# A change to a kernel

A Trainium2 kernel in raw Bass. Each change is traced through the code before it is run; then its result is given, and at the end why.

## The inputs

From the reference program:

~~~python
kernel_name = 'mk_adaln_d1_jaxref_r4_0fc955'
~~~

The reference program's inputs, by name, type and shape:

~~~text
L0_attn_x: float32 [2, 2048, 256]
L0_attn_ln_w: float32 [256]
L0_attn_ln_b: float32 [256]
L0_attn_f_W_in: float32 [1024, 256]
L0_attn_f_W_conv: float32 [512, 4]
L0_attn_f_b_conv: float32 [512]
L0_attn_f_W_x: float32 [48, 512]
L0_attn_f_W_dt: float32 [512, 16]
L0_attn_f_b_dt: float32 [512]
L0_attn_f_A_log: float32 [512, 16]
L0_attn_f_D: float32 [512]
L0_attn_f_W_out: float32 [256, 512]
L0_attn_b_W_in: float32 [1024, 256]
L0_attn_b_W_conv: float32 [512, 4]
L0_attn_b_b_conv: float32 [512]
L0_attn_b_W_x: float32 [48, 512]
L0_attn_b_W_dt: float32 [512, 16]
L0_attn_b_b_dt: float32 [512]
L0_attn_b_A_log: float32 [512, 16]
L0_attn_b_D: float32 [512]
L0_attn_b_W_out: float32 [256, 512]
L0_ffn_gate_w: float32 [8, 256]
L0_ffn_w1: float32 [8, 256, 256]
L0_ffn_b1: float32 [8, 256]
L0_ffn_w2: float32 [8, 256, 256]
L0_ffn_b2: float32 [8, 256]
L0_ffn_w3: float32 [8, 256, 256]
L0_ffn_b3: float32 [8, 256]
L0_ffn_sw1: float32 [512, 256]
L0_ffn_sw2: float32 [512, 256]
L0_ffn_sw3: float32 [256, 512]
L0_c: float32 [2, 256]
L0_wmod: float32 [256, 1536]
~~~

## The kernel

This version passes the check below. Parts that the changes do not touch are left out, as marked.

~~~python
from contextlib import ExitStack
import concourse.bass as bass
from concourse import mybir
ALU = mybir.AluOpType
ACT = mybir.ActivationFunctionType
AX_X = mybir.AxisListType.X
F32 = mybir.dt.float32
U32 = mybir.dt.uint32
I32 = mybir.dt.int32
P = 128
BATCH, SEQ, DM = 2, 2048, 256
DI = 2 * DM
DS = 16
DR = DM // 16
TAPS = 4
HALO = TAPS - 1
TB = 512
NBLK = BATCH * SEQ // TB
SEG = SEQ // TB
NT = TB // P
KD = DM // P
NC = DI // P
GN = 4
NG = DS // GN
CH = P // GN
UNITS = NC * GN
STEPS = 2 * NBLK
ALL_UNITS = STEPS * UNITS
RING = 7
DBU = 3
NE = 8
EPS = 1e-5
ROWS = 2 * DS
PAIRS = 2 * BATCH * SEQ
TILES = PAIRS // P + NE
T3 = NBLK * NT
UNROLL = 8
ROW = DM + 1 + BATCH
REGION = BATCH * SEQ + P
SPARE = NE * REGION
TOKENS = BATCH * SEQ
OUT_ROWS = TOKENS + 2 * NE * P
ORDER = [0, 3, 1, 2, 4, 7, 5, 6]
X_LOADS = [0, 1, 2, 2, 3, 3, 3, 3]
LAST = NBLK - 1
LATE = 4
ROUTE = 8
S_G, S_U, S_O = (3, 5), (4, 6), (7, 4)
F_CONST = 15
TAKEN = [n for n in range(NBLK) if n not in (SEG, NBLK - 1)] + [NBLK - 1, SEG]
CONV1_AT, XP2_AT, XP3_AT, CONV2_AT, CONV3_AT = (0, 1), (0, 3), (1, 0), (2, 0), (3, 3)
SILU_X_AT = (4, 3)
OUT_AT = [(4, 1), (5, 0)]
Z_AT = [(5, 2), (6, 1), (6, 3), (7, 1)]
FIRST_Z_AT = [(5, 0), (5, 2), (6, 0), (6, 1)]
SILU_Z_AT = (7, 3)
XDBL_AT = (8, 0)
FIRST_XDBL_AT = (9, 3)
FIRST_DT_AT = [(10, 0), (10, 3), (12, 0), (13, 1)]
DT_AT = [(9, 3), (10, 3), (12, 1), (13, 1)]
# ... lines 61 to 67 stand in the diff
            ("sum", 0, 1), ("x", 1, 0), ("sum", 0, 2), ("x", 1, 1), ("conv", 1, 0)]
    for q in range(STEPS):
        uses += [("conv", q + 1, 1), ("x", q + 1, 2), ("x", q + 1, 3), ("conv", q + 1, 2), ("conv", q + 1, 3)]
        uses += [("out", q - 1, 0), ("out", q - 1, 1)]
        uses += [("z", q, c) for c in range(NC)]
        if q == 0:
            uses += [("dt", 0, 3), ("sum", 0, 3)]
        uses += [("xdbl", q + 1, 0)]
        uses += [("dt", q + 1, 0), ("dt", q + 1, 1), ("sum", q + 1, 0), ("x", q + 2, 0), ("dt", q + 1, 2), ("sum", q + 1, 1)]
        uses += [("x", q + 2, 1), ("dt", q + 1, 3), ("sum", q + 1, 2), ("conv", q + 2, 0), ("sum", q + 1, 3)]
    uses += [("out", STEPS - 1, 0), ("out", STEPS - 1, 1)]
    return {use: n for n, use in enumerate(u for u in uses if 0 <= u[1] < STEPS)}
BANK_USE = bank_uses()
MOD_ORDER = [(0, 0), (1, 0), (0, 1), (0, 2), (1, 1), (1, 2)]
def mod_order(b, j):
    return MOD_ORDER.index((b, j))
def on_pool(U):
    return U % UNITS in POOL_UNITS
def vector_mults(U):
    return U + 1 - pool_mults(U)
def pool_mults(U):
    return len(POOL_UNITS) * (U // UNITS) + sum(u <= U % UNITS for u in POOL_UNITS)
def keeps_state(U):
    return U // UNITS // 2 % SEG < SEG - 1
def seeded(U):
    return U // UNITS // 2 % SEG > 0
def seeded_chunks(G):
    return sum(seeded(GN * g) for g in range(G))
def seeds(U):
    return 2 * sum(seeded(u) for u in range(U + 1))
def first_of(q):
    return 0 if q % 2 == 0 else TB - 1
def states_kept(U):
    return sum(keeps_state(u) for u in range(U + 1))
def mixer_and_experts(nc, A, out):
    with ExitStack() as top:
        sem = lambda name: top.enter_context(nc.semaphore(name))
        dram = lambda name, shape: nc.dram_tensor(name, shape, F32, kind="Internal").ap()
        xnT_dram = dram("xnT_scratch", (NBLK, P, KD * TB))
        t_dram = dram("t_scratch", (NBLK, P, NT * DM))
        bc_dram = dram("bc_scratch", (2, 2, 1, NG, GN, TB))
        dt_dram = dram("dt_scratch", (2, NC, GN, CH, TB))
        dtu_dram = dram("dtu_scratch", (2, CH, TB))
        taps_dram = dram("taps_scratch", (2 * NC, P, TAPS * P))
        slot_dram = dram("slot_scratch", (SPARE + NE * P, ROW))
        trash_dram = dram("trash_scratch", (NE * P, ROW))
        mod_dram = dram("mod_scratch", (P, BATCH * 4 * DM))
        psum = top.enter_context(nc.psum_tensor("psum", [P, 8, TB], F32))
        def pad_to(stack, address):
            if address > nc.sbuf_base:
                stack.enter_context(nc.sbuf_tensor(f"pad{address}", [P, (address - nc.sbuf_base) // 4], F32))
        keep = lambda name, shape, dt=F32: top.enter_context(nc.sbuf_tensor(name, shape, dt))
        ident = keep("ident", [P, P])
        mix = ExitStack()
        sb2 = lambda name, shape, dt=F32: mix.enter_context(nc.sbuf_tensor(name, shape, dt))
        w_x = sb2("w_x", [P, 2, NC, 48])
        w_dt = sb2("w_dt", [48, DI])
        early = nc.sbuf_base
        w_in = sb2("w_in", [P, 2, KD, 2 * DI])
        xnT = sb2("xnT", [P, 2, KD, TB])
        xp = sb2("xp", [P, 2, TB + HALO])
        taps = sb2("taps", [P, 2, TAPS, P])
        b_rep = [sb2("b_rep0", [P, NG, TB]), None]
        c_rep = [sb2("c_rep0", [P, NG, TB]), None]
        xc = sb2("xc", [P, 2, NC, TB])
        with_sums = nc.sbuf_base
        w_out = sb2("w_out", [P, 2, NC, DM])
        neg_a = sb2("neg_a", [P, 2, UNITS, NG])
        b_conv = sb2("b_conv", [P, 2, NC])
        b_dt = sb2("b_dt", [P, 2, NC])
        diag_d = sb2("diag_d", [P, 2, NC, P])
        same = sb2("same", [P, P])
        no_halo = sb2("no_halo", [P, HALO])
        ln_w = sb2("ln_w", [P, KD])
        ln_b = sb2("ln_b", [P, KD])
        halo = sb2("halo", [P, 2, NC, HALO])
        state = sb2("state", [P, 2, UNITS, NG, 1])
        sp_tmp = sb2("sp_tmp", [P, NC, TB])
        t_blk = sp_tmp[:, 0:2, :].rearrange("p a b -> p (a b)")
        x_dbl = sp_tmp[0:48, NC - 1, :]
# ... lines 148 to 188 left out
        before = sb3("before", [P, P])
# ... lines 190 to 277 left out
        same_set = sem("same_set")
# ... lines 279 to 316 left out
        dtu_done = sem("dtu_done")
        u_full = sem("u_full")
# ... lines 319 to 323 left out
        vector_mult_done = sem("vector_mult_done")
# ... lines 325 to 411 left out
        def mult_ready(eng, U):
            if on_pool(U):
                eng.wait_ge(pool_mult_done, pool_mults(U))
            else:
                eng.wait_ge(vector_mult_done, vector_mults(U))
# ... lines 417 to 419 left out
        def b_ready(eng, U):
            eng.wait_ge(b_loaded, 16 * GN * (U // UNITS + 1))
# ... lines 422 to 434 left out
        def _(sp):
# ... lines 436 to 475 left out
            def spread_rows(q):
# ... lines 477 to 484 left out
                if q >= 2:
                    last = UNITS * (q - 1) - 1
# ... lines 487 to 505 left out
                if G >= 2:
                    sp.wait_ge(exp_done, NG * GN * (G - 1))
                for a in range(GN):
                    sp.dma_start(dt_rep[a * CH:(a + 1) * CH, c % 2, :, :],
                                 dt_dram[q % 2, c].rearrange("j d t -> d j t")).then_inc(dt_loaded[c % 2], 16)
            def store_dtu(q, u):
                c, j = divmod(u, GN)
                n = pool_mults(UNITS * q + u)
                sp.wait_ge(dtu_done, NC * q + c + 1)
                if n > 2:
                    sp.wait_ge(dtu_loaded, 16 * GN * (n - 2))
                sp.dma_start(dtu_dram[n % 2], dtu[CH * j:CH * (j + 1), c, :]).then_inc(dtu_stored, 16)
            def load_dtu(q, u):
                n = pool_mults(UNITS * q + u)
                sp.wait_ge(dtu_stored, 16 * n)
                if n > 1:
                    sp.wait_ge(pool_mult_done, n - 1)
                for a in range(GN):
                    sp.dma_start(dtu_rep[a * CH:(a + 1) * CH, 0, :], dtu_dram[n % 2]).then_inc(dtu_loaded, 16)
            def spread_dtu(q, u):
                store_dtu(q, u)
                load_dtu(q, u)
            def load_sum(q):
                if q > 0:
                    sp.wait_ge(t_stored, 16 * q)
                else:
                    for n in range(NBLK):
                        sp.wait_ge(h_stored[n], 16)
                for c in range(2):
                    drained(sp, "sum", min(q + 1, STEPS - 1), c)
                sp.dma_start(t_blk, t_dram[block_of(q)]).then_inc(t_loaded, 16)
            def store_sum(q):
                for b in range(2):
                    drained(sp, "out", q, b)
                sp.dma_start(t_dram[block_of(q)], t_blk).then_inc(t_stored, 16)
            for k in range(6):
                if k == NC:
                    sp.wait_ge(late_taps_built, NC * TAPS)
                    sp.dma_start(taps_dram[NC:2 * NC].rearrange("k p n -> p k n"),
                                 taps_out[:, NC:2 * NC].rearrange("p k t m -> p k (t m)")).then_inc(taps_kept[1], 16)
                    sp.wait_ge(taps_kept[1], 16)
                load_taps(*divmod(k, NC))
            spread_rows(0)
            sp.wait_ge(mod_step, 6)
            sp.dma_start(mod_dram, mod[:, :, 2:6, :]).then_inc(mod_stored, 16)
            spread_dt(0, 0)
            store_dtu(0, POOL_UNITS[0])
            store_dt(0, 1)
            load_dtu(0, POOL_UNITS[0])
            spread(c_rep, 0, 1, c_loaded)
            def keep_tokens(n):
                sp.wait_ge(h_done, NT * (n + 1))
                sp.dma_start(t_dram[ORDER[n]], H[:, ORDER[n] * NT:(ORDER[n] + 1) * NT, :].rearrange("p t d -> p (t d)")
                             ).then_inc(h_stored[n], 16)
            for q in range(STEPS):
                if q == 0:
                    store_dt(0, 2)
                spread_dt(q, 1)
                if q == 0:
                    for n in range(1, LATE):
                        keep_tokens(n)
                    sp.dma_start(xnT_dram[ORDER[1]], xnT[:, 1].rearrange("p k t -> p (k t)")).then_inc(xnT_second, 16)
                    load_taps(1, 2)
                if q == 0:
                    load_taps(1, 3)
                    keep_turned(4)
                    for n in range(LATE, NBLK):
                        keep_tokens(n)
                    keep_turned(5)
                if q > 0:
                    store_dt(q, 3)
                    load_sum(q - 1)
                spread_dtu(q, 7)
                if q == 0:
                    keep_turned(6)
                spread_dt(q, 2)
                if q == 0:
                    keep_turned(LAST)
                if q + 2 < STEPS:
                    load_taps(q + 2, 0)
# ... lines 586 to 597 stand in the diff
                spread_dtu(q, 15)
                if q + 1 < STEPS:
                    store_dt(q + 1, 0)
                    spread_dt(q + 1, 0)
                    store_dt(q + 1, 1)
                    if q + 2 < STEPS:
                        load_taps(q + 2, 2)
                    spread_dtu(q + 1, 3)
                    store_dt(q + 1, 2)
                    if q + 2 < STEPS:
                        load_taps(q + 2, 3)
            load_sum(STEPS - 1)
            filled(sp, "z", STEPS - 1, NC - 1)
            sp.wait_ge(xp_ready, 3 * NC * STEPS)
            sp.wait_ge(prod_done, UNITS * (STEPS - 1))
            sp.wait_ge(chunk_summed, NC * (STEPS - 1))
            sp.wait_ge(mod_stored, 16)
            for dst, name in ((gate, "gate"), (fmod, None)):
                sp.dma_start(dst[:], mod_dram if name is None else A[name]).then_inc(f_gate_loaded, 16)
            def load_block(p):
                n = TAKEN[p]
                if p >= 2:
                    sp.wait_ge(f_x1, 2 * p - 2)
                sp.dma_start(x1[:, n * NT:(n + 1) * NT, :].rearrange("p t d -> p (t d)"), A["x"][n]
                             ).then_inc(f_in[p % 2], 16)
                sp.dma_start(tin[:, p % 2].rearrange("p t d -> p (t d)"), t_dram[n]).then_inc(f_in[p % 2], 16)
            load_block(0)
            load_block(1)
            for dst, name in ((sw1, "sw1"), (sw2, "sw2"), (sw3, "sw3")):
                sp.dma_start(dst[:], A[name]).then_inc(f_sw_loaded, 16)
            load_block(2)
            sp.wait_ge(trash_set, 2)
            for half, dst in enumerate((trash_dram, slot_dram[SPARE:SPARE + NE * P])):
                sp.dma_start(dst.rearrange("(a p) d -> p a d", p=P), trash[:, half * NE:(half + 1) * NE, :]
                             ).then_inc(trash_kept, 16)
            sp.dma_start(out[TOKENS:OUT_ROWS].rearrange("(a p) d -> p a d", p=P), trash[:, :, 0:DM]
                         ).then_inc(trash_kept, 16)
            load_block(3)
            store_sum(STEPS - 1)
            sp.wait_ge(t_stored, 16 * STEPS)
            for dst, name in ((w13, "w13"), (b13, "b13"), (w2, "w2")):
                src = A[name].broadcast_to((P, A[name].shape[1])) if name == "b13" else A[name]
                sp.dma_start(dst[:].rearrange("p a b -> p (a b)"), src).then_inc(f_w_loaded, 16)
            def store_block(p):
                n = TAKEN[p]
                sp.wait_ge(s_x1, 2 * p + 2)
                sp.dma_start(out[n * TB:(n + 1) * TB].rearrange("(p t) d -> p t d", t=NT), x1[:, rows_of(n), :]
                             ).then_inc(f_out, 16)
            for p in range(4, NBLK):
                load_block(p)
                store_block(p - 4)
            store_block(NBLK - 4)
            sp.wait_ge(f_x1, 2 * NBLK)
            sp.dma_start(b2.rearrange("p a b -> p (a b)"), A["b2"].broadcast_to((P, A["b2"].shape[1]))
                         ).then_inc(f_w_loaded, 16)
            store_block(NBLK - 3)
            store_block(NBLK - 2)
            def load_tile(s, r):
                row = nc.sync.value_load(first_row_u[0:1, bass.ds(s, 1)], min_val=0, max_val=SPARE + NE * P - P)
                sp.dma_start(xt[:, r % 4, :], slot_dram[bass.ds(row, P)]).then_inc(xt_loaded[r % 4], 16)
            sp.wait_ge(trash_kept, 48)
            sp.wait_ge(a_tables, 1)
            for e in range(NE):
                row = nc.sync.value_load(end_u[0:1, e:e + 1], min_val=0, max_val=SPARE - P)
                sp.dma_start(slot_dram[bass.ds(row, P)], trash_dram[e * P:(e + 1) * P]).then_inc(trash_kept, 16)
            sp.wait_ge(a_tables, 3)
            for r in range(4):
                sp.wait_ge(scattered[r], 16 * NT * 2 * NBLK // 4)
            sp.wait_ge(trash_kept, 16 * (3 + NE))
            for s in range(4):
                load_tile(s, s)
            store_block(NBLK - 1)
            def tiles(s, r):
                if not (isinstance(s, int) and s + 4 >= TILES):
                    sp.wait_ge(target_kept, s + 1)
                    sp.wait_ge(gate_done, s + 1)
                    wait_apart(sp)
                    load_tile(s + 4, r)
            tile_loop(sp, tiles)
            for r in range(4):
# ... lines 678 to 680 left out
        def _(pool):
# ... lines 682 to 743 left out
            def multiply(U):
# ... lines 745 to 748 left out
                nc.gpsimd.tensor_tensor(dbu[:, U % DBU, :, :], dtu_rep[:].broadcast_to((P, NG, TB)),
                                        b_rep[U // UNITS % 2][:], ALU.mult).then_inc(pool_mult_done, 1)
            def weigh(U):
                q = U // UNITS
                if U % UNITS == 0:
# ... lines 754 to 802 left out
            for T in range(ALL_UNITS):
                q, t = divmod(T, UNITS)
                ahead = q + 1 < STEPS
                if T + 2 < ALL_UNITS and on_pool(T + 2):
                    multiply(T + 2)
                if 0 < T < ALL_UNITS - 1:
                    weigh(T - 1)
                if t == 12 and ahead:
# ... lines 811 to 815 left out
                if t == 14 and ahead:
# ... lines 817 to 860 left out
        def _(act):
# ... lines 862 to 903 left out
                act.wait_ge(w_loaded, 16 * 5)
                nc.scalar.activation(neg_a[:], neg_a[:], ACT.Exp).then_inc(neg_a_done, 1)
                act.wait_ge(neg_a_done, 1)
                nc.scalar.activation(neg_a[:], neg_a[:], ACT.Copy, scale=-1.0).then_inc(neg_a_done, 1)
            normalise(0)
            act.wait_ge(ln_loaded, 32)
            def copy_turned(n, kd):
                act.wait_ge(xnT_full, KD * n + kd + 1)
                if n == 0:
                    bank, free = filled(act, "turn", 0, kd)
                else:
                    bank, free = turn_bank(n, kd), None
                if n >= 4 and kd == 0:
                    act.wait_ge(xnT_stored[n % 2], 16 * (n // 2 - n % 2))
                dst = xnT[:, n, kd, :] if n < 2 else xnT_out[:, n % 2, kd, :]
                nc.scalar.activation(dst, psum[:, bank, :], ACT.Identity, scale=ln_w[:, kd:kd + 1],
                                     bias=ln_b[:, kd:kd + 1]).then_inc(xnT_copied, 1)
                if n == 0:
                    act.wait_ge(xnT_copied, kd + 1)
                    act.sem_inc(free, 1)
            def keep_tokens(n):
                k = ORDER[n]
                act.wait_ge(h_done, NT * (n + 1))
                act.dma_start(t_dram[k], H[:, k * NT:(k + 1) * NT, :].rearrange("p t d -> p (t d)")
                              ).then_inc(h_stored[n], 16)
            def keep_turned(n):
                act.wait_ge(xnT_copied, KD * (n + 1))
                src = xnT[:, n] if n < 2 else xnT_out[:, n % 2]
                act.dma_start(xnT_dram[ORDER[n]], src.rearrange("p k t -> p (k t)")).then_inc(xnT_stored[n % 2], 16)
            def turn_copies(n):
                for kd in range(KD):
                    copy_turned(n, kd)
            def copy_xp(q, c):
                k = NC * q + c
                D = q % 2
                before, body, after = ((slice(0, HALO), slice(HALO, HALO + TB), slice(TB - HALO, TB)) if D == 0 else
                                       (slice(TB, TB + HALO), slice(0, TB), slice(0, HALO)))
                if k >= 2:
                    filled(act, "conv", *divmod(k - 2, NC))
                if q // 2 % SEG == 0:
                    nc.scalar.activation(xp[:, c % 2, before], no_halo[:], ACT.Copy).then_inc(xp_ready, 1)
                else:
                    act.wait_ge(xp_ready, 3 * (k - 2 * NC + 1))
                    nc.scalar.activation(xp[:, c % 2, before], halo[:, D, c, :], ACT.Copy).then_inc(xp_ready, 1)
                bank, free = filled(act, "x", q, c)
                nc.scalar.activation(xp[:, c % 2, body], psum[:, bank, :], ACT.Copy).then_inc(xp_ready, 1)
                act.wait_ge(xp_ready, 3 * k + 2)
                nc.scalar.activation(halo[:, D, c, :], xp[:, c % 2, body][:, after], ACT.Copy).then_inc(xp_ready, 1)
                act.sem_inc(free, 1)
            def copy_z(q, c):
                if c == 0 and q > 0:
                    filled(act, "out", q - 1, 1)
                if c == 0 and q == 0:
                    act.wait_ge(xnT_full, KD * (NBLK - 2))
                bank, free = filled(act, "z", q, c)
                nc.scalar.activation(sz[:, c, :], psum[:, bank, :], ACT.Copy).then_inc(free, 1)
            def copy_out(q, b):
                bank, free = filled(act, "out", q, b)
                nc.scalar.activation(t_blk[:, b * TB:(b + 1) * TB], psum[:, bank, :], ACT.Copy).then_inc(free, 1)
            def silu_z(q):
                for c in (NC - 2, NC - 1):
                    drained(act, "z", q, c)
                nc.scalar.activation(sz[:], sz[:], ACT.Silu).then_inc(sz_done, 1)
            def back_to_exp():
                nc.scalar.preload_act_table_set(EXP_AND_LN)
            def copy_conv(q, c):
                if q >= 2:
                    act.wait_ge(chunk_summed, NC * (q - 2) + c + 1)
                bank, free = filled(act, "conv", q, c)
                nc.scalar.activation(xc[:, q % 2, c, :], psum[:, bank, :], ACT.Identity,
                                     bias=b_conv[:, q % 2, c:c + 1]).then_inc(free, 1)
            def silu_xc(q):
                for c in (NC - 2, NC - 1):
                    drained(act, "conv", q, c)
                nc.scalar.activation(xc[:, q % 2], xc[:, q % 2], ACT.Silu).then_inc(xc_done, 1)
            def copy_x_dbl(q):
                if q > 0:
                    drained(act, "sum", q - 1, NC - 1)
                bank, free = filled(act, "xdbl", q, 0)
                nc.scalar.activation(x_dbl, psum[0:48, bank, :], ACT.Copy).then_inc(free, 1)
# ... lines 984 to 990 stand in the diff
                if c == NC - 1:
                    act.wait_ge(bc_stored, 16 * (q + 1))
                bank, free = filled(act, "dt", q, c)
                nc.scalar.activation(dt[:, c, :], psum[:, bank, :], ACT.Relu,
                                     bias=b_dt[:, q % 2, c:c + 1]).then_inc(sp_relu, 1)
                nc.scalar.activation(sp_tmp[:, c, :], psum[:, bank, :], ACT.Abs,
                                     bias=b_dt[:, q % 2, c:c + 1]).then_inc(free, 1)
                drained(act, "dt", q, c)
                nc.scalar.activation(sp_tmp[:, c, :], sp_tmp[:, c, :], ACT.Exp, scale=-1.0).then_inc(sp_exp, 1)
                act.wait_ge(sp_exp, k + 1)
                nc.scalar.activation(sp_tmp[:, c, :], sp_tmp[:, c, :], ACT.Ln, bias=1.0).then_inc(sp_done, 1)
            def copy_dt(q, c):
                bank, free = filled(act, "sum", q, c)
                nc.scalar.activation(dt[:, c, :], psum[:, bank, :], ACT.Copy).then_inc(free, 1)
            def save_state(U):
                q, u = divmod(U, UNITS)
                last = TB - 1 if q % 2 == 0 else 0
                act.wait_ge(scan_done, NG * (U + 1))
                nc.scalar.activation(state[:, q % 2, u, :, :], hst[:, U % RING, :, last:last + 1], ACT.Copy
                                     ).then_inc(state_saved, 1)
            def decay(U, i):
                q, u = divmod(U, UNITS)
                G, j = divmod(U, GN)
                K = NG * U + i
                if j == 0 and i == 0:
                    act.wait_ge(dt_loaded[G % 2], 16 * GN * (G // 2 + 1))
                if K >= 4:
                    act.wait_ge(scan_done, K - 3)
                kept = slice(0, TB) if i % 2 == q % 2 else (slice(1, TB) if q % 2 == 0 else slice(0, TB - 1))
                nc.scalar.activation(psum[:, PS_A + i, kept], dt_rep[:, G % 2, j, kept], ACT.Exp,
                                     scale=neg_a[:, q % 2, u, i:i + 1]).then_inc(exp_done, 1)
            def no_decay(q, pair):
                K, at = NG * UNITS * q + 2 * pair, first_of(q)
                if K >= 4:
                    act.wait_ge(scan_done, K - 2)
                nc.scalar.activation(psum[:, PS_A + 2 * pair + 1 - q % 2, at:at + 1], no_halo[:, 0:1], ACT.Copy
                                     ).then_inc(no_decay_set, 1)
            def first_decays(G):
                q, c = divmod(G, NC)
                at = first_of(q)
                act.wait_ge(dt_loaded[G % 2], 16 * GN * (G // 2 + 1))
                if seeded_chunks(G) > 0:
                    act.wait_ge(seed_done, 2 * GN * seeded_chunks(G))
                for j in range(GN):
                    nc.scalar.activation(first_decay[:, j, :], neg_a[:, q % 2, GN * c + j, :], ACT.Exp,
                                         scale=dt_rep[:, G % 2, j, at:at + 1]).then_inc(first_decay_done, 1)
            def seed(U, pair):
                q, u = divmod(U, UNITS)
                i, at = 2 * pair + 1 - q % 2, first_of(q)
                act.wait_ge(first_decay_done, GN * (seeded_chunks(U // GN) + 1))
                mult_ready(act, U)
                first = dbu[:, U % DBU, i, at:at + 1]
                nc.scalar.activation(first, first_decay[:, u % GN, i:i + 1], ACT.Identity,
                                     scale=state[:, q % 2, u, i, :], bias=first).then_inc(seed_done, 1)
            act.wait_ge(half_set, 3)
            turn_copies(0)
            for n, (j, half) in enumerate(((1, 0), (2, 1))):
                for b in range(BATCH):
                    nc.scalar.activation(mod_size[:, n, b, :], psum[:, 3 * b + j, half * DM:(half + 1) * DM], ACT.Abs
                                         ).then_inc(mod_copied, 1)
            for c in range(2):
                copy_xp(0, c)
            keep_tokens(0)
            keep_turned(0)
            late_taps()
            copy_conv(0, 0)
            normalise(1)
            copy_conv(0, 1)
            for c in range(2, NC):
                copy_xp(0, c)
            normalise(2)
            copy_conv(0, 2)
            normalise(3)
            copy_conv(0, 3)
            silu_xc(0)
            back_to_exp()
            turn_copies(1)
            copy_x_dbl(0)
            softplus(0, 0)
            normalise(4)
# ... lines 1071 to 1125 left out
            for T in range(ALL_UNITS):
                q, t = divmod(T, UNITS)
                ahead = q + 1 < STEPS
                for n in range(NG):
# ... lines 1130 to 1139 left out
                    if n == 1 and t % GN == GN - 1 and T + 1 < ALL_UNITS and seeded(T + 1):
                        first_decays((T + 1) // GN)
                    first_units(T, n)
                    if q > 0 and ahead:
# ... lines 1144 to 1160 left out
                    if (t, n) == (XDBL_AT if q > 0 else FIRST_XDBL_AT) and ahead:
# ... lines 1162 to 1170 left out
                    if ahead:
# ... lines 1172 to 1182 left out
            act.wait_ge(scan_done, NG * ALL_UNITS)
            act.wait_ge(pool_mult_done, pool_mults(ALL_UNITS - 1))
# ... lines 1185 to 1273 left out
        def _(dve):
# ... lines 1275 to 1311 left out
            def multiply(U):
                dve.wait_ge(u_full, vector_mults(U))
                b_ready(dve, U)
                dbu_free(dve, U)
                nc.vector.tensor_tensor(dbu[:, U % DBU, :, :],
                                        psum[:, PS_U:PS_U + 1, :].broadcast_to((P, NG, TB)),
                                        b_rep[U // UNITS % 2][:], ALU.mult).then_inc(vector_mult_done, 1)
            def scan(U, pair):
                q, u = divmod(U, UNITS)
# ... lines 1321 to 1453 left out
            for T in range(ALL_UNITS):
                q, t = divmod(T, UNITS)
                if T + 1 < ALL_UNITS and not on_pool(T + 1):
# ... lines 1457 to 1478 left out
            dve.wait_ge(scan_done, NG * ALL_UNITS)
            for T in range(ALL_UNITS - 2, ALL_UNITS):
# ... lines 1481 to 1583 left out
        def _(pe):
# ... lines 1585 to 1601 left out
                    elif n > LATE or (n == LATE and kd > 0):
                        pe.wait_ge(xnT_copied, KD * n + kd)
                    elif n < LATE:
                        pe.wait_ge(xnT_copied, KD * (n - 1))
                for tt in range(NT):
                    ins = nc.tensor.transpose(psum[:, bank, tt * P:(tt + 1) * P],
                                              xn[:, n % 4, tt, kd * P:(kd + 1) * P], ident[:])
                ins.then_inc(xnT_full, 1)
                if n == 0:
                    pe.wait_ge(xnT_full, kd + 1)
                    pe.sem_inc(bank_full[kd], 1)
            def turn_block(n):
                for kd in range(KD):
                    turn_xn(n, kd)
            def project_x(q, c):
                if c == 0:
                    if q < 2:
                        pe.wait_ge(xnT_copied, KD * (q + 1))
                        if q == 0:
                            pe.wait_ge(w_in_loaded, 16)
                        else:
                            pe.wait_ge(w_late, 32)
                    else:
                        pe.wait_ge(xnT_loaded[q % 2], 16 * (q // 2))
                bank, full = take_bank(pe, "x", q, c)
                for k in range(KD):
                    ins = nc.tensor.matmul(psum[:, bank, :], w_in[:, q % 2, k, c * P:(c + 1) * P],
                                           xnT[:, q % 2, k, :], start=(k == 0), stop=(k == KD - 1))
                ins.then_inc(full, 1)
            def project_z(q, c):
                bank, full = take_bank(pe, "z", q, c)
                for k in range(KD):
                    ins = nc.tensor.matmul(psum[:, bank, :], w_in[:, q % 2, k, DI + c * P:DI + (c + 1) * P],
                                           xnT[:, q % 2, k, :], start=(k == 0), stop=(k == KD - 1))
                ins.then_inc(full, 1)
            def convolve(q, c):
                k = NC * q + c
                pe.wait_ge(taps_loaded[c % 2], 16 * (k // 2 + 1))
                pe.wait_ge(xp_ready, 3 * k + 2)
                bank, full = take_bank(pe, "conv", q, c)
                for j in range(TAPS):
                    at = j if q % 2 == 0 else HALO - j
                    ins = nc.tensor.matmul(psum[:, bank, :], taps[:, c % 2, j, :], xp[:, c % 2, at:at + TB],
                                           start=(j == 0), stop=(j == TAPS - 1))
                ins.then_inc(full, 1)
            def project_out(q, b):
                if b == 0:
                    if q == 0:
                        pe.wait_ge(w_out_done, 1)
                    pe.wait_ge(t_loaded, 16 * (q + 1))
                    pe.wait_ge(yg_done, NC * (q + 1))
                bank, full = take_bank(pe, "out", q, b)
                nc.tensor.matmul(psum[:, bank, :], ident[:], t_blk[:, b * TB:(b + 1) * TB], start=True, stop=False)
                for half in range(2):
                    tok = slice((2 * b + half) * P, (2 * b + half + 1) * P)
                    for c in range(NC):
                        ins = nc.tensor.matmul(psum[:, bank, half * DM:(half + 1) * DM],
                                               sz[:, c, tok], w_out[:, q % 2, c, :],
                                               start=False, stop=(half == 1 and c == NC - 1))
                ins.then_inc(full, 1)
            def project_xdbl(q):
                pe.wait_ge(xc_done, q + 1)
                bank, full = take_bank(pe, "xdbl", q, 0)
                for c in range(NC):
                    ins = nc.tensor.matmul(psum[0:48, bank, :], w_x[:, q % 2, c, :], xc[:, q % 2, c, :],
                                           start=(c == 0), stop=(c == NC - 1))
                ins.then_inc(full, 1)
            def project_dt(q, c):
                if c == 0:
                    drained(pe, "xdbl", q, 0)
                bank, full = take_bank(pe, "dt", q, c)
                rows = slice(ROWS, ROWS + DR) if q % 2 == 0 else slice(0, DR)
                nc.tensor.matmul(psum[:, bank, :], w_dt[rows, c * P:(c + 1) * P], x_dbl[rows, :],
                                 start=True, stop=True).then_inc(full, 1)
            def sum_parts(q, c):
                pe.wait_ge(sp_relu, NC * q + c + 1)
                bank, full = take_bank(pe, "sum", q, c)
                nc.tensor.matmul(psum[:, bank, :], ident[:], dt[:, c, :], start=True, stop=False)
                pe.wait_ge(sp_done, NC * q + c + 1)
                nc.tensor.matmul(psum[:, bank, :], ident[:], sp_tmp[:, c, :], start=False, stop=True).then_inc(full, 1)
            def spread_input(U):
                G, j = divmod(U, GN)
                c = G % NC
                if j == 0:
                    pe.wait_ge(dtu_done, G + 1)
                if U > 0:
                    pe.wait_ge(vector_mult_done, vector_mults(U) - 1)
                part = slice(CH * j, CH * (j + 1))
                nc.tensor.matmul(psum[:, PS_U, :], same[part, :], dtu[part, c, :], start=True, stop=True
                                 ).then_inc(u_full, 1)
            def sum_chunk(G):
                q, c = divmod(G, NC)
                if G > 0:
                    pe.wait_ge(yg_done, G)
                else:
                    pe.wait_ge(diag_done, 2)
                    pe.wait_ge(xnT_copied, KD * NBLK)
                nc.tensor.matmul(psum[:, PS_Y, :], diag_d[:, q % 2, c, :], xc[:, q % 2, c, :], start=True, stop=False)
                pe.wait_ge(prod_done, GN * (G + 1))
                for i in range(NG):
                    for j in range(GN):
                        ins = nc.tensor.matmul(psum[CH * j:CH * (j + 1), PS_Y, :], same[:, 0:CH],
                                               hst[:, (GN * G + j) % RING, i, :], start=False, stop=(i == NG - 1))
                ins.then_inc(chunk_summed, 1)
            turn_block(0)
            for c in range(2):
                project_x(0, c)
            for c in range(2):
                convolve(0, c)
            for c in range(2, NC):
                project_x(0, c)
            for c in range(2, NC):
                convolve(0, c)
            turn_block(1)
            pe.wait_ge(w_loaded, 16 * 5)
            project_xdbl(0)
            for c in range(2):
                project_dt(0, c)
            sum_parts(0, 0)
            for n in range(2, LATE):
                turn_block(n)
            turn_xn(4, 0)
            project_dt(0, 2)
            sum_parts(0, 1)
            pe.wait_ge(same_set, 8)
            spread_input(0)
            project_x(1, 0)
            spread_input(1)
            sum_parts(0, 2)
            project_x(1, 1)
            spread_input(2)
            convolve(1, 0)
            turn_xn(4, 1)
            for T in range(ALL_UNITS):
                q, t = divmod(T, UNITS)
                ahead = q + 1 < STEPS
                if T == 1:
                    project_x(1, 2)
                if T == 5:
                    project_z(0, 1)
                    turn_xn(LAST, 1)
                    for c in range(2, NC):
                        project_z(0, c)
                if T == 6:
                    project_dt(0, 3)
                if q > 0:
                    if t == 3:
                        project_out(q - 1, 0)
                    if t == 4:
                        project_out(q - 1, 1)
                        project_z(q, 0)
                    if t == 6:
                        project_z(q, 2)
                if ahead:
                    if t == 9:
                        project_dt(q + 1, 0)
                        project_dt(q + 1, 1)
                    if t == 11:
# ... lines 1760 to 1770 stand in the diff
                    project_xdbl(1)
                if T == 0:
                    convolve(1, 1)
                    turn_xn(5, 0)
                if T == 1:
                    turn_xn(5, 1)
                if T == 2:
                    project_x(1, 3)
                    convolve(1, 2)
                    turn_xn(6, 0)
                if T == 3:
                    convolve(1, 3)
                    turn_xn(6, 1)
                if T == 4:
                    project_z(0, 0)
                    turn_xn(LAST, 0)
                if q > 0 and ahead:
                    if t == 0:
                        convolve(q + 1, 2)
                    if t == 2:
                        convolve(q + 1, 3)
                if q > 0 and t == 5:
                    project_z(q, 1)
                if q > 0 and t == 6:
                    project_z(q, 3)
                    if ahead:
                        project_xdbl(q + 1)
                if ahead and t in range(10, 10 + NC):
                    sum_parts(q + 1, t - 10)
                if q + 2 < STEPS:
                    if t == 10:
                        project_x(q + 2, 0)
                    if t == 11:
                        project_x(q + 2, 1)
                    if t == 12:
                        convolve(q + 2, 0)
                    if t == 14:
                        convolve(q + 2, 1)
                    if t == 15:
                        project_x(q + 2, 2)
                        project_x(q + 2, 3)
            def turn(p):
                n = TAKEN[p]
                pe.wait_ge(f_h2, NT * (p + 1))
                for kd in range(KD):
                    if p > 0:
                        pe.wait_ge(t_free[kd], p)
                    for tt in range(NT):
                        ins = nc.tensor.transpose(psum[:, kd, tt * P:(tt + 1) * P],
                                                  h2[:, n * NT + tt, kd * P:(kd + 1) * P], ident[:])
                    ins.then_inc(t_full[kd], 1)
            def router(n):
                for kd in range(KD):
                    pe.wait_ge(t_free[kd], n + 1)
                if n > 0:
                    pe.wait_ge(a_taken, n)
                for tt in range(NT):
                    for kd in range(KD):
                        ins = nc.tensor.matmul(psum[:, 2, tt * NE:(tt + 1) * NE],
                                               h2T[:, n % 2, kd, tt * P:(tt + 1) * P], gate[:, kd, :],
                                               start=(kd == 0), stop=(kd == KD - 1))
                ins.then_inc(f_logits, 1)
            def count_places(p):
                pe.wait_ge(a_mask, p + 1)
                at = lambda tt: psum[:, 2, (NT + tt) * NE:(2 * NT + 1) * NE]
                nc.tensor.matmul(at(0), before[:], mask[:, p % 2, :, :].rearrange("p t e -> p (t e)"),
                                 start=True, stop=False)
                for away in range(1, NT + 1):
                    ins = nc.tensor.matmul(at(away), ones[:],
                                           mask[:, p % 2, 0:NT + 1 - away, :].rearrange("p t e -> p (t e)"),
                                           start=False, stop=(away == NT))
                ins.then_inc(a_placed, 1)
            def shared_hidden(c, j):
                for bank, w, free, full in ((S_G[c % 2], sw1, s_silu, s_g_full), (S_U[c % 2], sw2, s_u, s_u_full)):
                    if NC * j + c > 1:
                        pe.wait_ge(free, NC * j + c - 1)
                    if bank == S_O[1] and j > 0:
                        pe.wait_ge(s_o_mul, 2 * j)
                    for k in range(KD):
                        ins = nc.tensor.matmul(psum[:, bank, :], w[:, k, c * P:(c + 1) * P], h2T[:, j % 2, k, :],
# ... lines 1851 to 1865 left out
            sum_chunk(ALL_UNITS // GN - 1)
# ... lines 1867 to 1944 left out
def states_on_partitions(w):
    w = w.reshape(NC * GN, CH, NG, GN)
    return w.transpose(3, 1, 0, 2).reshape(P, UNITS, NG)
# ... lines 1948 to 1992 left out
~~~

## The check

Each version is built for the chip and then run in the instruction-level simulator with its race detector on. The run must end, and the outputs must be finite and agree with the reference within bounds. A version can fail by a data race, a semaphore race, a deadlock, NaN or inf, wrong values, a read of memory that it has not written, or a refusal by the build. The simulator fills memory that was never written with NaN and refuses most reads of bytes that still belong to an earlier tile.

## Change 1, to the kernel above

~~~diff
--- before.py
+++ after.py
@@ -61,7 +61,7 @@
 COPY_DT_AT = [(11, 1), (12, 2), (13, 3), (15, 2)]
 XP0_AT, XP1_AT, CONV0_AT = (11, 3), (12, 3), (14, 1)
 EXP_AND_LN = "natural_log_exp_and_others"
-POOL_UNITS = (3, 7, 9, 11, 15)
+POOL_UNITS = (3, 7, 10, 12, 15)
 def bank_uses():
     uses = [("turn", 0, 0), ("turn", 0, 1), ("x", 0, 0), ("x", 0, 1), ("conv", 0, 0), ("conv", 0, 1), ("x", 0, 2), ("x", 0, 3),
             ("conv", 0, 2), ("conv", 0, 3), ("xdbl", 0, 0), ("dt", 0, 0), ("dt", 0, 1), ("sum", 0, 0), ("dt", 0, 2),
@@ -586,12 +586,12 @@
                     load_taps(q + 2, 1)
                 if q > 0:
                     store_sum(q - 1)
-                spread_dtu(q, 9)
+                spread_dtu(q, 10)
                 if q + 2 < STEPS:
                     load_xnT(q + 2)
-                spread_dtu(q, 11)
                 if q == 0:
                     store_dt(0, 3)
+                spread_dtu(q, 12)
                 spread_dt(q, 3)
                 if q + 1 < STEPS:
                     spread_rows(q + 1)
@@ -984,7 +984,7 @@
             def softplus(q, c):
                 k = NC * q + c
                 if q > 0:
-                    act.wait_ge(u_full, vector_mults(UNITS * (q - 1) + GN * c + 2))
+                    act.wait_ge(u_full, vector_mults(UNITS * (q - 1) + GN * c + GN - 1))
                     act.wait_ge(dtu_stored, 16 * pool_mults(UNITS * (q - 1) + GN * c + GN - 1))
                 if c == 0 and q >= 2:
                     act.wait_ge(t_stored, 16 * (q - 1))
@@ -1760,11 +1760,11 @@
                         project_dt(q + 1, 2)
                     if t == 12:
                         project_dt(q + 1, 3)
-                if (t == 9 and q > 0) or (t == 13 and ahead) or T == 5:
+                if t == 8 or (t == 13 and ahead) or T == 5:
                     spread_input(T + 3)
                 if t % GN == 1 and T > GN:
                     sum_chunk(T // GN - 1)
-                if 0 < T < ALL_UNITS - 2 and not on_pool(T + 2) and T != 6 and (t != 10 or q == 0) and t != 14:
+                if 0 < T < ALL_UNITS - 2 and not on_pool(T + 2) and T != 6 and t != 9 and t != 14:
                     spread_input(T + 2)
                 if T == 8:
                     sum_parts(0, 3)
~~~

### Trace

1. Hunks, in order.
 - `POOL_UNITS` becomes (3, 7, 10, 12, 15). Every `on_pool`, `pool_mults` and `vector_mults` value follows it.
 - SP: units 10 and 12 are spread through `dtu_dram` and `dtu_rep`. `store_dt(0, 3)` now comes before the second spread.
 - ACT `softplus`: the `u_full` threshold moves from offset 2 to `GN - 1`.
 - PE: the `spread_input` schedule into bank `PS_U` changes at t = 7, 8, 9 and 10.

2. Is each vector unit spread once and in order? The vector units are 0, 1, 2, 4, 5, 6, 8, 9, 11, 13, 14. The prologue spreads 0, 1, 2.
 - Step q=0: T=2,3,4 give 4,5,6. T=5 gives 8, and T=6 is excluded. T=7 gives 9, T=8 gives 11 by `t == 8`, and its T+2=10 is a pool unit. T=9 is excluded and T=10 meets pool unit 12. T=11,12 give 13,14. T=13 gives 16, T=14 is excluded, T=15 gives 17.
 - Middle step: t=0 gives 2, t=2,3,4 give 4,5,6, t=6 gives 8, t=7 gives 9, t=8 gives 11, and the rest match.
 - Last step: t=13 is not `ahead`, and `T < ALL_UNITS - 2` stops t=14.
 Every unit appears once, ascending, so `u_full` equals `vector_mults(U)` when `multiply(U)` needs it.

3. Can the earlier `spread_input(11)` block PE for ever? `vector_mults(11)` is 9, so the wait is for 8, the multiply of unit 9. DVE issues that at the head of T=8 (`not on_pool(T + 1)`), after PE's T=7 spread. It does not need unit 11. In step 0, `sum_parts(0, 3)` follows on PE at T=8, so it now waits for multiply 9 instead of multiply 8. A cycle would need ACT to wait for that sum before the decays of unit 7. The ACT placement of `copy_dt(0, 3)` is left out, and nothing printed forms that cycle. At T=11 the wait is for multiply 11 (DVE T=10), and at T=12 for multiply 13 (DVE T=12). Both lie behind PE's position.

4. SP counts for q=0: units 3, 7, 10, 12, 15 have n = 1 to 5.
 - Unit 10 (n=3): `dtu_done` 3, `dtu_loaded` 64, then load after `pool_mult_done` 2.
 - Unit 12 (n=4): `dtu_done` 4, `dtu_loaded` 128, load after `pool_mult_done` 3, which is unit 10, issued by Pool at T=8.
 - Unit 15 (n=5): load after multiply 12, at Pool T=10.
 The `dtu_dram` parity and the single `dtu_rep` remain guarded by these waits. Chunk 3 of dt is stored before the `dtu_done` 4 wait, then `spread_dt(q, 3)` follows. Group 3's decays begin with unit 12, or in seeded steps with `first_decays` at t=11, so the delay behind multiply 10 does not close a cycle in the printed code.

5. Does `softplus` still protect chunk c? Chunk 2 has vector units 8, 9, 11. Offset 2 would count only through 10, while offset 3 counts 11. Chunk 0 with offset 3 counts the same as unit 2, because 3 is a pool unit. Chunk 3 counts 13 and 14. Pool units 10, 12 and 15 are covered by `dtu_stored` at `pool_mults(...+GN-1)`. For step q+1, chunk 3 at (13, 1) needs unit 14's spread (PE t=12) and unit 15's store. That store precedes its load's wait, so the threshold can be reached.

6. Does PE still wait for chunk 3 of `dtu`? The wait is `if j == 0: pe.wait_ge(dtu_done, G + 1)`. Unit 12 is the j=0 unit of chunk 3, and it left PE. `spread_input(13)` has j=1 and waits only for `vector_mult_done` at `vector_mults(13) - 1`, unit 11's multiply. So the direct guard is lost.
 What remains is DVE's own order. Multiply 11 is issued at the head of DVE's T=10, and the Trainium skill gives VectorE a strict FIFO queue. If the `dtu` op of chunk 3 precedes T=10 on DVE, multiply 11's increment follows that write.
 Its DVE place is left out (lines 1457 to 1478). The earlier schedule had PE wait for this chunk at t=9 when q > 0 and at T=10 when q = 0, with multiply 12 at DVE T=11. Step 0 is the tight case: the sum is issued at PE T=8, which suggests T=8 or T=9 for the product but does not prove it. A product later than multiply 11 would be a race on `dtu[part, 3, :]`.

7. Do other chunks lose their guard? Units 0, 4 and 8 stay on the vector side, so chunks 0 to 2 keep the j=0 wait, and units 9 and 11 follow 8 on PE. Pool's unit 12 is guarded by SP's `dtu_done` wait.

8. Are engines and operands still legal? Pool's multiply reads `dtu_rep` and `b_rep` and writes `dbu`, the same operands at other unit numbers and none in PSUM. Bank `PS_U` is rewritten only after the previous vector multiply, by the `- 1` wait.

9. Weighing: the counts, the spread order and the reuse waits close. The riskiest access is PE's read of `dtu` chunk 3 in `spread_input(13)`, ordered only by `pe.wait_ge(vector_mult_done, vector_mults(U) - 1)` and DVE's queue order. That is possible trouble, not shown trouble, and a deadlock around T=8 ranks below it. The forecast is a pass, with a data race as the main alternative.

Verdict before the run: it passes the check (chance of passing: 66 in 100).

### Result

The version failed with a data race.

~~~text
RaceCondition: Single-core race (core 0)
READ(dt) without proper synchronization with prior op WRITE(dt) which is Pool instruction #78, but this READ is only synchronized with Pool instructions through #76.
Prior Instruction I-2717 :  PL TensorTensor wait:S[dt_stored1]>=32 out=[dt.float32@dt_set+1536:[[2048, 128], [1, 512]]] in=[dt.float32@dt_set+1536:[[2048, 128], [1, 512]], dt.float32@xc_set+1536:[[4096, 128], [1, 512]]] op=AluOpType.mult  update:S[dtu_done]++1
Current Instruction I-16311 :  PE Matmult wait:S[vector_mult_done]>=9 out=[dt.float32@psum_set+2048:[[4096, 128], [1, 512]]] in=[dt.float32@dt_set+67072:[[2048, 32], [1, 512]], dt.float32@same_set+4096:[[128, 32], [1, 128]]] start_tensor_calc=True stop_tensor_calc=True tile_size=(32, 128) tile_position=(32, 0)  update:S[u_full]++1
  Fi
~~~

## Trying a fix

Step 6 found it. Pool instruction #78 is the chunk-3 write counted by `dtu_done`, not a DVE op. I-16311 is `spread_input(13)`: even with its `vector_mult_done` wait for 9, PE is synchronized with Pool only through #76. The `dtu_done` wait must follow the chunk's first vector unit, so it becomes unconditional.

~~~diff
--- before.py
+++ after.py
@@ -1683,6 +1683,5 @@
                 G, j = divmod(U, GN)
                 c = G % NC
-                if j == 0:
-                    pe.wait_ge(dtu_done, G + 1)
+                pe.wait_ge(dtu_done, G + 1)
                 if U > 0:
                     pe.wait_ge(vector_mult_done, vector_mults(U) - 1)
~~~

Unit 13 now waits for `dtu_done` at 4, the increment of the very Pool write named in the message. Units of chunks 0 to 2 repeat waits already met. The wait comes at PE T=11, later than the old wait of unit 12, and SP needs the same count for unit 12, so a new deadlock is unlikely. The left-out Pool lines and the later steps, which the race hid, are the remaining risk. Chance of passing: 86 in 100.

The patched version passed the check.

The run confirms the cure; the patched version was not run on a chip. The cause's "must follow the chunk's first vector unit" holds only in the sense that the wait must move with that unit. In order of issue it has to come before that unit's matmul, as the patch places it. "Units of chunks 0 to 2 repeat waits already met" is true of their later units only: their j=0 units make the wait for the first time, as before. Where PE already waited at j=0, later units repeat the same count on the same engine, so no order is added there and no part of the change is given up.

## Why change 1 failed

The rule, from the code and the message: PE may read a `dtu` chunk only behind a wait that orders the read after the chunk's product. `dtu_done` counts that product, and a chain of other waits that starts at it would serve as well.

In the kernel before the change, unit 12 was a vector unit. As the j=0 unit of its chunk it made PE wait for `dtu_done`, and unit 13 followed in PE's own order.

A chip is exposed as well: the Trainium skill's architecture page says engines run in parallel and synchronize only through semaphores. The failing version was not run on a chip, so wrong data there was not observed.

The trace in hindsight. Step 6 saw the loss ("So the direct guard is lost") and then rested the order on "What remains is DVE's own order", which step 9 repeats as "DVE's queue order". That the product runs on DVE was assumed; no printed line says so, and the message shows Pool. The FIFO rule cited orders DVE's own instructions and says nothing of another engine's write.

The printed code showed that the guard was open, though only the run could rule out a left-out line that closed it: unit 13's remaining wait reaches the multiply of unit 11. In `multiply`, that one waits for its own `u_full`, and of the `dtu_done` counts the spread on PE stood behind the one for chunk 2, not the one for chunk 3. No printed line ties the remaining `vector_mult_done` wait to the product of chunk 3. An open guard with no printed replacement should have set the forecast; step 9 called it "possible trouble" and gave a pass.

The counts in steps 2 and 4 hold on recount. Step 3's deadlock concern did not appear: the patched version passed with the same schedule.

To carry over. When units move between engines, list every wait issued only under a condition such as `j == 0`, and check that the reading engine still executes that unit; if not, find another wait that covers the next reader, or give that reader the wait.
